# Graph layer with edge messages, linear attention and routed expert feed-forward

A Trainium2 kernel in raw Bass, and a series of changes to it. Each change is traced through the code, then its result is given.

The kernel normalises 50 tiles of 128 node rows, then runs 50 key turns and 50 query turns, and finishes with a gate, an expert feed-forward over 116 tiles and a combining pass. In a key turn TensorE projects a tile and adds key moments into open sums in PSUM, and in a query turn it multiplies query products with those moments. Each of these 100 turns also handles one block of eight groups of 128 edges: GpSimd gathers rows, TensorE forms messages, ScalarE evacuates them and GpSimd scatter-adds them to DRAM. Many working buffers come in pairs chosen by the parity `k`. Every engine has its own instruction stream, and counting semaphores such as `s_msg`, `s_evac`, `s_tr` and `s_qn`, some raised in advance by `sem_inc`, order the streams.

## The inputs

The reference program's inputs, by name, type and shape:

~~~text
x: float32 [6250, 256]
src: int32 [100000]
dst: int32 [100000]
edge_weight: float32 [100000]
L0_mix_Wqkv: float32 [768, 256]
L0_mix_bqkv: float32 [768]
L0_mix_Wproj: float32 [256, 256]
L0_mix_bproj: float32 [256]
L0_mix_temperature: float32 [1, 8, 1, 1]
L0_ffn_gate_w: float32 [256, 16]
L0_ffn_gate_b: float32 [16]
L0_ffn_w1: float32 [16, 256, 512]
L0_ffn_b1: float32 [16, 512]
L0_ffn_w2: float32 [16, 512, 256]
L0_ffn_b2: float32 [16, 256]
L0_ffn_gamma: float32 [256]
L0_ffn_beta: float32 [256]
~~~

## The kernel

This version passes the check below. Parts that the changes do not touch are left out, as marked.

~~~python
from contextlib import ExitStack
import concourse.bass as bass
from concourse import mybir
ALU = mybir.AluOpType
ACT = mybir.ActivationFunctionType
AX = mybir.AxisListType
F32 = mybir.dt.float32
I32 = mybir.dt.int32
U32 = mybir.dt.uint32
P = 128
N = 6250
E = 100000
C = 256
H, D = 8, 32
X = 16
F = 512
FC = F // P
NT = 50
NP = NT * P
EB = 8
NB = 2 * NT
assert NT * P >= N and NB * EB * P >= E
DW = 48
VH = D + 1
KC = 4
NACC = 2
AR = NP + P
SCALE = float(D) ** 0.25
EPS_N = 1e-12
EPS_LN = 1e-5
U = 5
NU = NT // U
R = NP + P
FT = 116
FTL = FT + 4
assert FT >= (2 * NP + X * (P - 1)) // P
ZR = X * R + 20 * P
def program(nc, x, srcT, dstT, wT, wqkvT, bqkv, wprojT, bproj, temp, gate_w, gate_b, w1, b1T, w2, b2,
            gamma, beta, out):
    with ExitStack() as ctx:
        def sb(name, shape, dt=F32):
            return ctx.enter_context(nc.sbuf_tensor(name, shape, dt))
        def sem(name):
            return ctx.enter_context(nc.semaphore(name))
        def sems(name, n):
            return [sem(f"{name}{i}") for i in range(n)]
        ds = bass.ds
        def window(t, offset, dims):
            a = t
            return bass.AP(tensor=a.tensor, offset=a.offset + offset, ap=[list(a.ap[0])] + dims)
        xn_dram = nc.dram_tensor("xn_dram", [NP, C], F32).ap()
        acc_dram = [nc.dram_tensor(f"acc_dram{k}", [AR, C], F32).ap() for k in range(NACC)]
        z_dram = nc.dram_tensor("z_dram", [ZR, C], F32).ap()
        y_dram = nc.dram_tensor("y_dram", [FT * P, C], F32).ap()
# ... lines 55 to 190 left out
        bank = [ctx.enter_context(nc.psum_tensor(f"bank{k}", [P, 512], F32)) for k in range(4)]
        bqk = ctx.enter_context(nc.psum_tensor("bqk", [P, 1024], F32))
        b6 = ctx.enter_context(nc.psum_tensor("b6", [P, 512], F32))
        b7 = ctx.enter_context(nc.psum_tensor("b7", [P, 512], F32))
# ... lines 195 to 197 left out
        def chunk_out(c):
            return bank[c // 15][:, (c % 15) * VH:(c % 15 + 1) * VH]
# ... lines 200 to 287 left out
        NCONST = 21
        NCLOAD = 16 * 8
        QI = 9
# ... lines 291 to 293 left out
            def load_x(i, k):
                u = 2 * i + k
                sp.dma_start(rows[:, ds(u * U, U), :],
                             x[ds(u * U * P, U * P), :].rearrange("(u p) c -> p u c", p=P)).then_inc(s_xin[k], 16)
# ... lines 298 to 317 left out
            def load_xr(i, k):
                sp.dma_start(xin[k], x[ds((2 * i + k) * P, P), :]).then_inc(s_xr[k], 16)
# ... lines 320 to 349 left out
            def load_tile(t, k):
                row = sp.value_load(rowI[0:1, ds(t, 1)], min_val=0, max_val=ZR - P)
                ex = sp.value_load(expI[0:1, ds(t, 1)], min_val=0, max_val=X - 1)
                sp.dma_start(zt[k], z_dram[ds(row, P), :]).then_inc(s_ztin[k], 16)
                sp.dma_start(b2t[k], bass.AP(tensor=b2.tensor, offset=b2.offset + ex * C, ap=[[0, P], [1, C]])).then_inc(s_b2in[k], 16)
# ... lines 355 to 379 left out
        def _(pool):
            n = [0]
            def done(ins):
                n[0] += 1
                ins.then_inc(s_const, 1)
            def masked(t, pattern, op, base, cm, fill, also=None):
                pool.wait_ge(s_const, n[0])
                done(pool.affine_select(out=t, in_=t, pattern=pattern, compare_op=op, fill=fill, base=base,
                                        channel_multiplier=cm))
            pool.memset(zero, 0.0).then_inc(s_zero, 1)
            done(pool.memset(ident[:], 0.0))
            done(pool.memset(upper[:], 1.0))
            done(pool.memset(lower, 1.0))
            done(pool.memset(ones[:], 1.0))
# ... lines 394 to 397 left out
            done(pool.memset(eps[:], EPS_LN))
            done(pool.iota(iota16[:], [[1, X]], base=0, channel_multiplier=0, allow_small_or_imprecise_dtypes=True))
            done(pool.iota(base16[:], [[R, X]], base=0, channel_multiplier=0, allow_small_or_imprecise_dtypes=True))
            done(pool.iota(dummy, [[0, 1]], base=NP, channel_multiplier=1, allow_small_or_imprecise_dtypes=True))
            masked(ident[:], [[-1, P]], ALU.not_equal, 0, 1, 1.0)
            masked(upper[:], [[1, P]], ALU.is_gt, 0, -1, 0.0)
            masked(lower, [[-1, P]], ALU.is_gt, 0, 1, 0.0)
            masked(mask_l, [[-D, 4], [0, VH]], ALU.is_ge, 0, 1, 0.0)
# ... lines 406 to 411 left out
            def gather(b, j, k):
                pool.wait_ge(s_msg, EB * b + j + 1)
                pool.sem_inc(s_here, 1)
                pool.indirect_dma_start(out=gx[j], out_offset=None, in_=xn_dram,
                                        in_offset=bass.IndirectOffsetOnAxis(ap=dstb[k][:, j:j + 1], axis=0)
                                        ).then_inc(s_gath[j], 16)
            def scatter(b, j, k, first=False):
                pool.wait_ge(s_evac, 4 * b + j // 2 + 5)
                if j >= 2:
                    pool.wait_ge(s_scat[j - 2], 16 * b + 16)
                elif not first:
                    pool.wait_ge(s_scat[j + 6], 16 * b)
                pool.sem_inc(s_here, 1)
                pool.indirect_dma_start(out=acc_dram[j % 2], in_=msg[:, j, :],
                                        out_offset=bass.IndirectOffsetOnAxis(ap=idxb[k][:, j:j + 1], axis=0),
                                        in_offset=None, compute_op=ALU.add).then_inc(s_scat[j], 16)
            def turn(b, k, first=False):
                pool.wait_ge(s_prep, b + 2)
                for j in range(EB):
                    gather(b + 1, j, 1 - k)
                    if j == 0:
                        pool.wait_ge(s_idx, b + 1)
                    scatter(b, j, k, first)
            pool.wait_ge(s_xnst, 16 * NU)
            pool.wait_ge(s_prep, 1)
            for j in range(EB):
                gather(0, j, 0)
            pool.wait_ge(s_zeroed, 16 * EB)
            turn(0, 0, first=True)
            turn(1, 1)
            with pool.Fori(1, NB // 2 - 1) as i:
                turn(2 * i, 0)
                turn(2 * i + 1, 1)
            turn(NB - 2, 0)
            pool.wait_ge(s_idx, NB)
            for j in range(EB):
                scatter(NB - 1, j, 1)
            with pool.Fori(0, NU // 2) as i:
                for k in range(2):
                    pool.wait_ge(s_idxz, 2 * i + k + 1)
# ... lines 452 to 459 left out
            pool.memset(zeros, 0.0).then_inc(s_dz, 1)
            pool.iota(thr, [[P, NT]], base=0, channel_multiplier=0, allow_small_or_imprecise_dtypes=True).then_inc(s_dz, 1)
            pool.iota(tau, [[1, FTL]], base=0, channel_multiplier=0, allow_small_or_imprecise_dtypes=True).then_inc(s_dz, 1)
            pool.wait_ge(s_tail, 16 * (20 + X) + 1)
            with pool.Fori(0, NU // 2) as i:
                for k in range(2):
                    pool.wait_ge(s_idxc, 2 * i + k + 1)
# ... lines 467 to 473 left out
        def _(act):
# ... lines 475 to 481 left out
            act.dma_start(b1c[:], b1T).then_inc(s_cload, 16)
            act.sem_inc(s_evac, 4)
            act.sem_inc(s_qq, 3)
            act.sem_inc(f_zTe, 2)
            act.sem_inc(f_hTe, 2)
            act.wait_ge(s_const, NCONST)
            act.wait_ge(s_cload, NCLOAD)
            def answer(q, out_, in_, func, **kw):
                act.wait_ge(s_ask, q + 1)
                act.activation(out_, in_, func, **kw).then_inc(s_act, 1)
            with act.Fori(0, NU) as u:
                answer(u, std5[:], mv[:, ds(u * U, U), 1:2].rearrange("p u o -> p (u o)"), ACT.Sqrt, bias=eps[:])
            def evac(b, q):
                act.wait_ge(s_msg, EB * b + 2 * q + 2 + EB)
                if not (isinstance(b, int) and b == 0):
                    for j in (2 * q, 2 * q + 1):
                        act.wait_ge(s_scat[j], 16 * b)
                act.activation(msg[:, 2 * q:2 * q + 2, :], ps_msg, ACT.Copy).then_inc(s_evac, 1)
            def key_turn(s, k):
                act.activation(xst[k], rows[:, ds(s, 1), :].rearrange("p o c -> p (o c)"), ACT.Copy).then_inc(s_xst, 1)
                act.wait_ge(s_xTp, s + 1)
                act.activation(xT[k], ps_xT.rearrange("p (c n) -> p c n", c=2), ACT.Copy).then_inc(s_xT, 1)
                act.wait_ge(s_bias, s + 2)
                act.activation(sq, qkvb[:, 0:2 * C], ACT.Square).then_inc(s_sq, 1)
                act.wait_ge(s_acc, s + 1)
                act.activation(v1[k][:, :, 1:VH], qkvb[:, 2 * C:3 * C].rearrange("p (h d) -> p h d", h=H), ACT.Copy,
                               scale=rscale[:, ds(s, 1)])
                act.activation(v1[k][:, :, 0:1], ones[:, 0:H].unsqueeze(2), ACT.Copy,
                               scale=rscale[:, ds(s, 1)]).then_inc(s_v1, 1)
                evac(s, 0)
                evac(s, 1)
                answer(NU + s, nrm, ss, ACT.Sqrt)
                evac(s, 2)
                evac(s, 3)
            act.wait_ge(s_xn, NU)
            key_turn(0, 0)
            key_turn(1, 1)
            with act.Fori(1, NT // 2) as i:
                key_turn(2 * i, 0)
                key_turn(2 * i + 1, 1)
            def query_turn(s, k):
                q = rows[:, ds(s, 1), :].rearrange("p o (h d) -> p (o h) d", h=H)
                act.activation(kc[k].rearrange("p (h d) -> p h d", h=H), q, ACT.Copy)
                act.activation(kd[k][:, :, 0:D], q, ACT.Copy)
                act.activation(kd[k][:, :, D:DW], q[:, :, 0:16], ACT.Copy).then_inc(s_qd, 1)
                for m in range(QI):
                    act.wait_ge(s_qtr, QI * s + m + 1)
                    act.wait_ge(s_yi, QI * s + m + 1)
                    w = 3 if m == 0 else KC
                    act.activation(qq[m % 3][:, 0:w, :], bank[m % 3][:, 0:w * P].rearrange("p (g n) -> p g n", g=w),
                                   ACT.Copy).then_inc(s_qq, 1)
                evac(NT + s, 0)
                evac(NT + s, 1)
                act.wait_ge(s_oTp, s + 1)
                act.activation(oT[k], ps_oT.rearrange("p (c n) -> p c n", c=2), ACT.Copy).then_inc(s_oT, 1)
                evac(NT + s, 2)
                evac(NT + s, 3)
            act.wait_ge(s_mom, 1)
            with act.Fori(0, NT // 2) as i:
                query_turn(2 * i, 0)
                query_turn(2 * i + 1, 1)
            with act.Fori(0, NU // 2) as i:
                for k in range(2):
                    u = 2 * i + k
                    answer(NU + NT + 2 * u, std5[:], mv[:, ds(u * U, U), 1:2].rearrange("p u o -> p (u o)"),
                           ACT.Sqrt, bias=eps[:])
                    act.wait_ge(s_ask, NU + NT + 2 * u + 2)
                    for j in range(U):
# ... lines 550 to 552 left out
                    for j in range(U):
                        act.wait_ge(s_zTp, u * U + j + 1)
                        act.activation(zT[j % 2][:], ps_zT[j % 2].rearrange("p (c n) -> p c n", c=2),
                                       ACT.Copy).then_inc(s_zT, 1)
            na = NU + NT + NU
            nq = NU + NT + 2 * NU
            act.wait_ge(s_ask, nq + 1)
            act.activation(topv[:, :, 1], topv[:, :, 1], ACT.Exp).then_inc(s_act, 1)
            def evac_zT(t, k):
                act.wait_ge(f_zT, t + 1)
                act.activation(zT[k % 2][:], ps_zT[k % 2].rearrange("p (c n) -> p c n", c=2), ACT.Copy).then_inc(f_zTe, 1)
            act.wait_ge(s_tab, 1)
            evac_zT(0, 0)
            evac_zT(1, 1)
            with act.Fori(0, FT // 4) as i:
                for k in range(4):
                    t = 4 * i + k
# ... lines 570 to 575 left out
                    evac_zT(t + 2, k)
            with act.Fori(0, NU // 2) as i:
                for k in range(2):
                    u = 2 * i + k
# ... lines 580 to 585 left out
                    a.then_inc(s_zc, 1)
                    answer(q0 + 1, std5[:], mvc[:, :, 1], ACT.Sqrt, bias=eps[:])
                    act.wait_ge(s_ask, q0 + 3)
                    for j in range(U):
# ... lines 590 to 593 left out
        def _(v):
            n = [0]
            base = [0]
            def mark(ins):
                n[0] += 1
                ins.then_inc(s_dve, 1)
            def join():
                v.wait_ge(s_dve, base[0] + n[0])
            def link(ins):
                mark(ins)
                join()
            def loop(first, last, body):
                start = base[0] + n[0]
                per = body_steps[body]
                with v.Fori(first, last) as i:
                    base[0], n[0] = start + (i - first) * per, 0
                    body(i, False)
                    assert n[0] == per, n[0]
                base[0], n[0] = start + (last - first) * per, 0
            def flat(a):
                return a.rearrange("p o c -> p (o c)")
            def tile(t):
                return flat(rows[:, ds(t, 1), :])
# ... lines 617 to 626 left out
            def row_stats(row, mv_of, r, q):
                for j in range(U):
                    mark(v.bn_stats(st[:, j, :], row(j)))
                join()
                v.sem_inc(s_here, 1)
                for j in range(U):
                    mark(v.bn_aggr(mv5[:, j, :], st[:, j, :]))
                join()
                link(v.tensor_copy(mv_of, mv5[:]))
                v.sem_inc(s_ask, 1)
                v.wait_ge(s_act, q + 1)
                link(v.reciprocal(r, std5[:]))
            def norm_pair(i, first):
                for k in range(2):
                    u = 2 * i + k
                    v.wait_ge(s_xin[k], 16 * (i + 1))
                    row_stats(lambda j: tile(u * U + j), mv[:, ds(u * U, U), :],
                              rstd[:, ds(u * U, U)], u)
                    for j in range(U):
                        t = u * U + j
                        a = v.tensor_scalar(tile(t), tile(t), flat(mv[:, ds(t, 1), 0:1]), rstd[:, ds(t, 1)],
                                            ALU.subtract, ALU.mult)
                    a.then_inc(s_xn, 1)
            def prep(b, k):
                v.wait_ge(s_msg, EB * b)
                mark(v.tensor_copy(srcb[k], flat(srcI[:, ds(b, 1), :])))
                mark(v.tensor_copy(wb[k], flat(wE[:, ds(b, 1), :])))
                v.tensor_copy(dstb[k][:], flat(dstI[:, ds(b, 1), :])).then_inc(s_prep, 1)
            def equal(b, j, k):
                if j % 4 == 0:
                    v.wait_ge(s_tr, 2 * b + j // 4 + 1)
                v.wait_ge(s_msg, EB * b + j + 1)
                v.wait_ge(s_d, EB * b + j + 1)
                v.tensor_scalar(wd[j], ps_src[:, j % 4, :], srcb[k][:, j:j + 1], wb[k][:, j:j + 1],
                                ALU.is_equal, ALU.mult)
                v.scalar_tensor_tensor(out=junk[j % 4], in0=ps_src[:, j % 4, :], scalar=srcb[k][:, j:j + 1], in1=lower,
                                       op0=ALU.is_equal, op1=ALU.mult, accum_out=cnt[:, j:j + 1]).then_inc(s_d, 1)
            def scatter_rows(b, k):
                v.wait_ge(s_d, EB * b + EB + 4)
                link(v.tensor_scalar(dup, cnt, 1.0, None, ALU.min))
                link(v.tensor_scalar(ddd, srcb[k], dummy[:, 0:1], -1.0, ALU.subtract, ALU.mult))
                link(v.tensor_tensor(ddd, ddd, dup, ALU.mult))
                v.wait_ge(s_evac, 4 * b + 4)
                v.tensor_tensor(idxb[k][:], srcb[k], ddd, ALU.add).then_inc(s_idx, 1)
            def shifted(k, h):
                return v.tensor_tensor(kk[k][:, h], window(kd[k], h * DW, [[0, 16], [1, D]]),
                                       window(kd[k], h * DW, [[1, 16], [1, D]]), ALU.mult)
            def shift16(k):
                return v.tensor_tensor(k16[k].rearrange("p (h i) -> p h i", h=H), kd[k][:, :, 0:16], kd[k][:, :, 16:32],
                                       ALU.mult)
            def key_pair(i, first):
                for k in range(2):
                    s = 2 * i + k
                    for j in range(4):
                        equal(s, j, k)
                    v.wait_ge(s_qkv, s + 1)
                    if not (first and k == 0):
                        v.wait_ge(s_v1, s)
                    v.tensor_tensor(qkvb, bqk[:, 0:3 * C], bqkv_b, ALU.add).then_inc(s_bias, 1)
                    v.wait_ge(s_sq, s + 1)
                    link(v.tensor_reduce(ss, sq.rearrange("p (g d) -> p g d", d=D), AX.X, ALU.add))
                    link(v.scalar_tensor_tensor(out=ss, in0=ss, scalar=1e-30, in1=ssc, op0=ALU.max, op1=ALU.mult))
                    v.sem_inc(s_ask, 1)
                    for j in range(4, EB):
                        equal(s, j, k)
                    v.wait_ge(s_act, NU + s + 1)
                    link(v.tensor_scalar(nrm, nrm, EPS_N, None, ALU.max))
                    link(v.reciprocal(rn, nrm))
                    link(v.tensor_tensor(rn, rn, fac, ALU.mult))
                    qh = qkvb[:, 0:C].rearrange("p (h d) -> p h d", h=H)
                    kh = qkvb[:, C:2 * C].rearrange("p (h d) -> p h d", h=H)
                    rq = rn[:, 0:H].unsqueeze(2)
                    rk_ = rn[:, H:2 * H].unsqueeze(2)
                    v.wait_ge(s_acc, s + 1)
                    mark(v.tensor_tensor(kc[k].rearrange("p (h d) -> p h d", h=H), kh, rk_.broadcast_to([P, H, D]), ALU.mult))
                    mark(v.tensor_tensor(kd[k][:, :, 0:D], kh, rk_.broadcast_to([P, H, D]), ALU.mult))
                    link(v.tensor_tensor(kd[k][:, :, D:DW], kh[:, :, 0:16], rk_.broadcast_to([P, H, 16]), ALU.mult))
                    v.tensor_tensor(tile(s).rearrange("p (h d) -> p h d", h=H), qh, rq.broadcast_to([P, H, D]), ALU.mult)
                    for h in range(H):
                        shifted(k, h)
                    shift16(k).then_inc(s_kk, 1)
                    scatter_rows(s, k)
                    prep(s + 1, 1 - k)
                    join()
            def query_pair(i, first):
                for k in range(2):
                    s = 2 * i + k
                    v.wait_ge(s_qd, s + 1)
                    shift16(k).then_inc(s_qn, 1)
                    for h in range(H):
                        shifted(k, h).then_inc(s_qn, 1)
                    for j in range(4):
                        equal(NT + s, j, k)
                    v.wait_ge(s_yi, QI * s + QI + 3)
                    link(v.tensor_tensor(yb.rearrange("p h e -> p (h e)"), ps_y, m0, ALU.add))
                    link(v.reciprocal(yr, yb[:, :, 0]))
                    v.tensor_tensor(on[k].rearrange("p (h d) -> p h d", h=H), yb[:, :, 1:VH],
                                    yr.unsqueeze(2).broadcast_to([P, H, D]), ALU.mult).then_inc(s_on, 1)
                    for j in range(4, EB):
                        equal(NT + s, j, k)
                    scatter_rows(NT + s, k)
                    prep(NT + s + 1, 1 - k)
                    v.wait_ge(s_pr, s + 1)
                    v.wait_ge(s_xr[k], 16 * (i + 1))
                    link(v.tensor_tensor(pr, ps_pr, bproj_b, ALU.add))
                    v.tensor_tensor(tile(s), pr, xin[k], ALU.add).then_inc(s_x1, 1)
            def gate_pair(i, first):
                for k in range(2):
                    u = 2 * i + k
                    mine = rows[:, ds(u * U, U), :]
                    v.wait_ge(s_accl, 32 * (u + 1))
                    link(v.tensor_tensor(mine, mine, accb[:, 0], ALU.add))
                    link(v.tensor_tensor(mine, mine, accb[:, 1], ALU.add))
                    v.sem_inc(s_bx, 1)
                    row_stats(lambda j: tile(u * U + j), mv[:, ds(u * U, U), :],
                              rstd[:, ds(u * U, U)], NU + NT + u)
                    link(v.scalar_tensor_tensor(out=nbias[:, ds(u * U, U)],
                                                in0=mv[:, ds(u * U, U), 0:1].rearrange("p u o -> p (u o)"), scalar=-1.0,
                                                in1=rstd[:, ds(u * U, U)], op0=ALU.mult, op1=ALU.mult))
                    if not first:
                        v.wait_ge(s_zsc[k], 160 * i)
                    v.sem_inc(s_ask, 1)
# ... lines 749 to 766 left out
                    join()
                    link(v.tensor_tensor(cc, oh[0][:], oh[1][:], ALU.add))
                    v.sem_inc(s_cc, 1)
                    mark(v.tensor_reduce(csum[:], cc.rearrange("p u e -> p e u"), AX.X, ALU.add))
                    v.wait_ge(s_rk, u + 1)
                    join()
                    mark(v.tensor_tensor(crun[:], crun[:], csum[:], ALU.add))
                    link(v.tensor_tensor(rk, ps_rk.rearrange("p (u e) -> p u e", u=U),
                                         base16[:].unsqueeze(1).broadcast_to([P, U, X]), ALU.add))
                    for m in range(2):
# ... lines 777 to 781 left out
            def combine_pair(i, first):
                for k in range(2):
# ... lines 784 to 787 left out
                    for m in range(2):
# ... lines 789 to 792 left out
                        join()
                    if not (isinstance(i, int) and i == NU // 2 - 1):
                        v.tensor_copy(idxz[k][:], posT[:, ds((u + 2) * U, U), :]).then_inc(s_idxc, 1)
                    row_stats(lambda j: zc[k][:, j, :], mvc, rc, NU + NT + NU + 1 + u)
# ... lines 797 to 800 left out
                    link(v.tensor_tensor(fn, fn, gamma_b.unsqueeze(1).broadcast_to([P, U, C]), ALU.mult))
                    if not first:
                        v.wait_ge(s_ost[k], 16 * i)
                    link(v.tensor_tensor(fc[k], fn, beta_b.unsqueeze(1).broadcast_to([P, U, C]), ALU.add))
# ... lines 805 to 815 left out
            v.wait_ge(s_zeroed, 16 * EB)
            prep(0, 0)
            join()
            key_pair(0, True)
            loop(1, NT // 2, key_pair)
            v.wait_ge(s_acc, NT + 2)
# ... lines 822 to 834 left out
            loop(0, NT // 2, query_pair)
            gate_pair(0, True)
            loop(1, NU // 2, gate_pair)
            join()
# ... lines 839 to 873 left out
            def copy_h(t, k):
                v.wait_ge(f_h, t + 1)
                v.tensor_copy(hs[k % 2], ps_h[k % 2][:]).then_inc(f_hs, 1)
            def expert_four(i, first):
                for k in range(4):
                    t = 4 * i + k
                    copy_h(t + 1, k + 1)
                    v.wait_ge(f_y, t + 1)
                    v.wait_ge(s_b2in[k], 16 * (i + 1))
                    if not first:
                        v.wait_ge(s_yst[k], 16 * i)
                    v.tensor_tensor(yo[k], ps_y2[k % 2], b2t[k], ALU.add).then_inc(f_yo, 1)
            body_steps[expert_four] = 0
            copy_h(0, 0)
            expert_four(0, True)
            loop(1, FT // 4, expert_four)
            v.wait_ge(s_gb, 32)
            for k in range(2):
                v.tensor_copy(idxz[k][:], posT[:, k * U:(k + 1) * U, :]).then_inc(s_idxc, 1)
            combine_pair(0, True)
            loop(1, NU // 2 - 1, combine_pair)
            combine_pair(NU // 2 - 1, False)
        @block.tensor
        def _(pe):
            pe.sem_inc(s_msg, EB)
            pe.sem_inc(s_acc, 2)
            pe.sem_inc(s_yi, 3)
            pe.wait_ge(s_const, NCONST)
            pe.wait_ge(s_cload, NCLOAD)
            def turn_src(b, g, k):
                pe.wait_ge(s_d, EB * b + 4 * g + 4)
                for j in range(4):
                    a = pe.transpose(ps_src[:, j, :], srcb[k][:, 4 * g + j:4 * g + j + 1].broadcast_to([P, P]), ident[:])
                a.then_inc(s_tr, 1)
            def message(b, q):
                pe.wait_ge(s_evac, 4 * b + q + 4)
                for j in (2 * q, 2 * q + 1):
                    pe.wait_ge(s_d, EB * b + j + 5)
                    pe.wait_ge(s_gath[j], 16 * (b + 1))
                    pe.matmul(ps_msg[:, j % 2, :], wd[j], gx[j], start=True, stop=True).then_inc(s_msg, 1)
            def moments(s, k, part_, first=False):
                started = set() if first else {0, 1, 2, 3}
                def add(b, out_, lhsT, rhs):
                    a = pe.matmul(out_, lhsT, rhs, start=b not in started, stop=False, skip_group_check=True)
                    started.add(b)
                    return a
# ... lines 920 to 922 left out
                for h in ((0, 1), (2, 3, 4), (5, 6, 7))[part_]:
                    for g in range(KC):
                        c = h * KC + g
                        if first and c in (4 * 2, 4 * 5) and c // 15 == (c - 1) // 15:
                            started.add(c // 15)
                        add(c // 15, chunk_out(c), kk[k][:, h, 4 * g:4 * g + 4, :].rearrange("p s i -> p (s i)"), v1[k][:, h, :])
                if part_ == 2:
                    va = v1[k].rearrange("p h e -> p (h e)")
                    for g in range(2):
                        cols = va[:, W4 * g:W4 * (g + 1)]
                        add(2, sum_k[g], kc[k][:, g * P:(g + 1) * P], cols)
                        add(3, sum_16[g], k16[k], cols)
                        a = add(2 if g == 0 else 3, sum_v[g], ones[:], cols)
                    a.then_inc(s_acc, 1)
            def key_turn(s, k, first=False, second=False):
                turn_src(s, 0, k)
                pe.wait_ge(s_xst, s + 1)
                pe.wait_ge(s_bias, s + 1)
                for c in range(2):
                    a = pe.transpose(ps_xT[:, c * P:(c + 1) * P], xst[k][:, c * P:(c + 1) * P], ident[:])
                a.then_inc(s_xTp, 1)
                pe.wait_ge(s_xT, s + 1)
                for lo, hi in ((0, 512), (512, 3 * C)):
                    for c in range(2):
                        a = pe.matmul(bqk[:, lo:hi], xT[k][:, c, :], wqkv[:, c, lo:hi], start=(c == 0), stop=(c == 1))
                a.then_inc(s_qkv, 1)
                message(s, 0)
                if not first:
                    moments(s - 1, 1 - k, 0, second)
                message(s, 1)
                turn_src(s, 1, k)
                if not first:
                    moments(s - 1, 1 - k, 1, second)
                message(s, 2)
                if not first:
                    moments(s - 1, 1 - k, 2, second)
                message(s, 3)
            pe.wait_ge(s_prep, 1)
            key_turn(0, 0, first=True)
            pe.wait_ge(s_prep, 2)
            key_turn(1, 1, second=True)
            with pe.Fori(1, NT // 2) as i:
                for k in range(2):
                    s = 2 * i + k
                    pe.wait_ge(s_prep, s + 1)
                    key_turn(s, k)
            for part_ in range(3):
                moments(NT - 1, 1, part_)
            pe.wait_ge(s_mom, 1)
            def query_item(s, m, k):
                pe.wait_ge(s_qq, QI * s + m + 1)
                pe.wait_ge(s_qn, QI * s + m + 1)
                if m == 0:
                    parts = [k16[k], kc[k][:, 0:P], kc[k][:, P:2 * P]]
                else:
                    parts = [kk[k][:, m - 1, 4 * g:4 * g + 4, :].rearrange("p s i -> p (s i)") for g in range(KC)]
                for g, src in enumerate(parts):
                    a = pe.transpose(bank[m % 3][:, g * P:(g + 1) * P], src, ident[:])
                a.then_inc(s_qtr, 1)
            def sum_item(s, m, k):
                pe.wait_ge(s_qq, QI * s + m + 4)
                if m == 0:
                    pe.matmul(ps_y, qq[0][:, 0, :], m16, start=True, stop=False, skip_group_check=True)
                    for g in range(2):
                        a = pe.matmul(ps_y[:, W4 * g:W4 * (g + 1)], qq[0][:, 1 + g, :], m1[:, g, :], start=False, stop=False,
                                      skip_group_check=True)
                else:
                    h = m - 1
                    for g in range(KC):
                        a = pe.matmul(ps_y[:, VH * h:VH * (h + 1)], qq[m % 3][:, g, :], m2[:, KC * h + g, :], start=False,
                                      stop=(m == QI - 1 and g == KC - 1), skip_group_check=True)
                a.then_inc(s_yi, 1)
            with pe.Fori(0, NT // 2) as i:
                for k in range(2):
                    s = 2 * i + k
                    pe.wait_ge(s_qd, s + 1)
                    for m in range(QI):
                        query_item(s, m, k)
                        if m >= 2:
                            sum_item(s, m - 2, k)
                    sum_item(s, QI - 2, k)
                    sum_item(s, QI - 1, k)
                    pe.wait_ge(s_prep, NT + s + 1)
                    turn_src(NT + s, 0, k)
                    message(NT + s, 0)
                    message(NT + s, 1)
                    turn_src(NT + s, 1, k)
                    pe.wait_ge(s_on, s + 1)
                    for c in range(2):
                        a = pe.transpose(ps_oT[:, c * P:(c + 1) * P], on[k][:, c * P:(c + 1) * P], ident[:])
                    a.then_inc(s_oTp, 1)
                    message(NT + s, 2)
                    message(NT + s, 3)
                    pe.wait_ge(s_oT, s + 1)
                    for c in range(2):
                        a = pe.matmul(ps_pr, oT[k][:, c, :], wproj[:, c, :], start=(c == 0), stop=(c == 1))
                    a.then_inc(s_pr, 1)
            with pe.Fori(0, NU // 2) as i:
                for k in range(2):
                    u = 2 * i + k
                    for j in range(U):
                        pe.wait_ge(s_z, u * U + j + 1)
                        for c in range(2):
                            a = pe.transpose(ps_zT[j % 2][:, c * P:(c + 1) * P], zt5[k][:, j, c * P:(c + 1) * P], ident[:])
                        a.then_inc(s_zTp, 1)
                        pe.wait_ge(s_zT, u * U + j + 1)
                        for c in range(2):
                            a = pe.matmul(ps_lg[:, j * X:(j + 1) * X], zT[j % 2][:, c, :], gw[:, c, :], start=(c == 0),
                                          stop=(c == 1))
                    a.then_inc(s_lg, 1)
                    pe.wait_ge(s_cc, u + 1)
                    pe.matmul(ps_rk, upper[:], cc.rearrange("p u e -> p (u e)"), start=True, stop=False,
                              skip_group_check=True)
                    a = pe.matmul(ps_rk.rearrange("p (u e) -> p u e", u=U), ones[:],
                                  crun[:].unsqueeze(1).broadcast_to([P, U, X]), start=False, stop=False, skip_group_check=True)
                    for j in range(U - 1):
                        later = U - 1 - j
                        a = pe.matmul(ps_rk[:, (j + 1) * X:U * X].rearrange("p (u e) -> p u e", u=later), ones[:],
                                      cc[:, j:j + 1, :].broadcast_to([P, later, X]), start=False, stop=(j == U - 2),
                                      skip_group_check=True)
                    a.then_inc(s_rk, 1)
            pe.wait_ge(s_cc, NU + 1)
            pe.matmul(ps_cnt, ones[:], crun[:], start=True, stop=True).then_inc(s_cnt, 1)
            def turn_z(t, k):
                pe.transpose(ps_zT[k % 2][:, 0:P], zt[k % 4][:, 0:P], ident[:])
                pe.transpose(ps_zT[k % 2][:, P:2 * P], zt[k % 4][:, P:2 * P], ident[:]).then_inc(f_zT, 1)
            def hidden(t, k):
                ex = pe.value_load(expI[0:1, ds(t, 1)], min_val=0, max_val=X - 1)
                pe.wait_ge(f_zTe, t + 3)
                for c in range(2):
                    a = pe.matmul(ps_h[k % 2][:], zT[k % 2][:, c, :], w1s[:, ds(ex, 1), c, :].rearrange("p o f -> p (o f)"),
                                  start=(c == 0), stop=(c == 1))
                a.then_inc(f_h, 1)
# ... lines 1056 to 1060 left out
            hidden(0, 0)
            with pe.Fori(0, FT // 4) as i:
                for k in range(4):
                    t = 4 * i + k
# ... lines 1065 to 1079 left out
def kernel(x, src, dst, edge_weight, L0_mix_Wqkv, L0_mix_bqkv, L0_mix_Wproj, L0_mix_bproj, L0_mix_temperature,
           L0_ffn_gate_w, L0_ffn_gate_b, L0_ffn_w1, L0_ffn_b1, L0_ffn_w2, L0_ffn_b2, L0_ffn_gamma, L0_ffn_beta):
    import numpy as np
    import concourse.bacc as bacc
    from concourse.bass_utils import run_bass_kernel_spmd
    def edges(a):
        a = np.asarray(a)
        full = np.zeros(((NB + 1) * EB * P,), a.dtype)
        full[:E] = a
        return np.ascontiguousarray(full.reshape(-1, P).T)
# ... lines 1090 to 1100 left out
    }
    nc = bacc.Bacc("TRN2", target_bir_lowering=False, num_devices=1)
    args = [nc.dram_tensor(k, a.shape, mybir.dt.from_np(a.dtype), kind="ExternalInput").ap() for k, a in arrays.items()]
    args.append(nc.dram_tensor("y_out", (NP, C), F32, kind="ExternalOutput").ap())
# ... lines 1105 to 1108 left out
~~~

## The check

Each version is built for the chip and then run in the instruction-level simulator with its race detector on. The run must end, and the outputs must be finite and agree with the reference within bounds. A version can fail by a data race (a PSUM bank conflict among them), a semaphore race, a deadlock, NaN or inf, wrong values, a read of memory that it has not written, or a refusal by the build. The simulator fills memory that was never written with NaN and refuses most reads of bytes that still belong to an earlier tile.

## Change 1, to the kernel above

This one passes the check and is taken as given; some later changes start from it.

~~~diff
--- before.py
+++ after.py
@@ -648,7 +648,8 @@
                                             ALU.subtract, ALU.mult)
                     a.then_inc(s_xn, 1)
             def prep(b, k):
-                v.wait_ge(s_msg, EB * b)
+                if not (isinstance(b, int) and b == 0):
+                    v.wait_ge(s_msg, EB * b)
                 mark(v.tensor_copy(srcb[k], flat(srcI[:, ds(b, 1), :])))
                 mark(v.tensor_copy(wb[k], flat(wE[:, ds(b, 1), :])))
                 v.tensor_copy(dstb[k][:], flat(dstI[:, ds(b, 1), :])).then_inc(s_prep, 1)
~~~

## Change 2, to the kernel above

~~~diff
--- before.py
+++ after.py
@@ -497,33 +497,43 @@
                     for j in (2 * q, 2 * q + 1):
                         act.wait_ge(s_scat[j], 16 * b)
                 act.activation(msg[:, 2 * q:2 * q + 2, :], ps_msg, ACT.Copy).then_inc(s_evac, 1)
-            def key_turn(s, k):
+            def still_xn(s, k):
                 act.activation(xst[k], rows[:, ds(s, 1), :].rearrange("p o c -> p (o c)"), ACT.Copy).then_inc(s_xst, 1)
+            def evac_xT(s, k):
                 act.wait_ge(s_xTp, s + 1)
                 act.activation(xT[k], ps_xT.rearrange("p (c n) -> p c n", c=2), ACT.Copy).then_inc(s_xT, 1)
+            def key_turn(s, k, last=False):
+                if not last:
+                    still_xn(s + 1, 1 - k)
                 act.wait_ge(s_bias, s + 2)
                 act.activation(sq, qkvb[:, 0:2 * C], ACT.Square).then_inc(s_sq, 1)
+                answer(NU + s, nrm, ss, ACT.Sqrt)
                 act.wait_ge(s_acc, s + 1)
                 act.activation(v1[k][:, :, 1:VH], qkvb[:, 2 * C:3 * C].rearrange("p (h d) -> p h d", h=H), ACT.Copy,
                                scale=rscale[:, ds(s, 1)])
                 act.activation(v1[k][:, :, 0:1], ones[:, 0:H].unsqueeze(2), ACT.Copy,
                                scale=rscale[:, ds(s, 1)]).then_inc(s_v1, 1)
                 evac(s, 0)
-                evac(s, 1)
-                answer(NU + s, nrm, ss, ACT.Sqrt)
-                evac(s, 2)
-                evac(s, 3)
+                if not last:
+                    evac_xT(s + 1, 1 - k)
+                for q in range(1, 4):
+                    evac(s, q)
             act.wait_ge(s_xn, NU)
+            still_xn(0, 0)
+            evac_xT(0, 0)
             key_turn(0, 0)
             key_turn(1, 1)
-            with act.Fori(1, NT // 2) as i:
+            with act.Fori(1, NT // 2 - 1) as i:
                 key_turn(2 * i, 0)
                 key_turn(2 * i + 1, 1)
-            def query_turn(s, k):
+            key_turn(NT - 2, 0)
+            key_turn(NT - 1, 1, last=True)
+            def repeat_q(s, k):
                 q = rows[:, ds(s, 1), :].rearrange("p o (h d) -> p (o h) d", h=H)
-                act.activation(kc[k].rearrange("p (h d) -> p h d", h=H), q, ACT.Copy)
                 act.activation(kd[k][:, :, 0:D], q, ACT.Copy)
-                act.activation(kd[k][:, :, D:DW], q[:, :, 0:16], ACT.Copy).then_inc(s_qd, 1)
+                act.activation(kd[k][:, :, D:DW], q[:, :, 0:16], ACT.Copy)
+                act.activation(kc[k].rearrange("p (h d) -> p h d", h=H), q, ACT.Copy).then_inc(s_qd, 1)
+            def query_turn(s, k, last=False):
                 for m in range(QI):
                     act.wait_ge(s_qtr, QI * s + m + 1)
                     act.wait_ge(s_yi, QI * s + m + 1)
~~~

ScalarE's key turn now copies the next tile into `xst` early, answers the square root sooner and evacuates the next `xT` after `evac(s, 0)`, and the query copies move into `repeat_q`. Two things are to be checked: whether the `s_xTp` count awaited in `evac_xT(s + 1, 1 - k)` is reachable before `evac(s, 1)`, and whether each query tile gets its `kc` and `kd` copies and `s_qd` increment.

TensorE adds to `s_xTp` once per key tile, and `key_turn(s + 1, ...)` reaches that increment only after `message(s, 3)`. `message` waits for `s_evac` at `4 * b + q + 4`; the count starts at 4 by `act.sem_inc(s_evac, 4)` and grows by one per `evac`.

Take `s` = 0. `evac(0, 0)` raises `s_evac` to 5, which admits `message(0, 1)`. ScalarE then stands in `evac_xT(1, 1)`, asking `s_xTp` for 2 while tile 0 has made it 1. TensorE stands in `message(0, 2)`, asking `s_evac` for 6. The increment from 5 to 6 is that of `evac(0, 1)`, which follows `evac_xT(1, 1)` in ScalarE's stream. Each engine waits for the other, so the count is not reachable and the kernel deadlocks.

The query copies and `then_inc(s_qd, 1)` now stand in `repeat_q`. After its key turns ScalarE executes `act.wait_ge(s_mom, 1)` and a loop that calls only `query_turn`, whose first wait is on `s_qtr`. TensorE's `pe.wait_ge(s_qd, s + 1)` thus lacks its increment. This second fault belongs to the query phase, and key tile 0 stops first.

Verdict: it deadlocks.

Result: the version deadlocked.

~~~text
DeadlockException: Deadlock detected!
simulate(): machine quiescent with 14 timeline(s) still parked — deadlock:
  Core 0: ACT waits for PE, PE waits for ACT.
  The program has branches, so an instruction said to be still to come may never run.
  Core 0: ACT is stuck at I-1496 (Activation, kernel.py:504): s_xTp (Sem135) is 1 and must be >= 2. PE I-4772 (Matmult, kernel.py:952) would add 1, but comes 15 instructions after I-4751, where PE is stuck; 2 more instructions would add to it.
  Core 0: PE is stuck at I-4751 (Event
~~~

## Change 3, on top of change 1

~~~diff
--- before.py
+++ after.py
@@ -712,21 +712,27 @@
             def query_pair(i, first):
                 for k in range(2):
                     s = 2 * i + k
-                    v.wait_ge(s_qd, s + 1)
-                    shift16(k).then_inc(s_qn, 1)
-                    for h in range(H):
-                        shifted(k, h).then_inc(s_qn, 1)
+                    last = isinstance(s, int) and s == NT - 1
+                    def next_heads(a, b):
+                        if not last:
+                            for h in range(a, b):
+                                shifted(1 - k, h).then_inc(s_qn, 1)
                     for j in range(4):
                         equal(NT + s, j, k)
+                    prep(NT + s + 1, 1 - k)
+                    for j in range(4, EB):
+                        equal(NT + s, j, k)
+                    scatter_rows(NT + s, k)
+                    if not last:
+                        v.wait_ge(s_qd, s + 2)
+                        shift16(1 - k).then_inc(s_qn, 1)
+                    next_heads(0, 3)
                     v.wait_ge(s_yi, QI * s + QI + 3)
                     link(v.tensor_tensor(yb.rearrange("p h e -> p (h e)"), ps_y, m0, ALU.add))
                     link(v.reciprocal(yr, yb[:, :, 0]))
                     v.tensor_tensor(on[k].rearrange("p (h d) -> p h d", h=H), yb[:, :, 1:VH],
                                     yr.unsqueeze(2).broadcast_to([P, H, D]), ALU.mult).then_inc(s_on, 1)
-                    for j in range(4, EB):
-                        equal(NT + s, j, k)
-                    scatter_rows(NT + s, k)
-                    prep(NT + s + 1, 1 - k)
+                    next_heads(3, 7)
                     v.wait_ge(s_pr, s + 1)
                     v.wait_ge(s_xr[k], 16 * (i + 1))
                     link(v.tensor_tensor(pr, ps_pr, bproj_b, ALU.add))
~~~

VectorE's query turn now forms the next tile's shifted products instead of its own, and runs `prep`, the remaining `equal` calls and `scatter_rows` before the `s_yi` wait. Two things are to be checked: whether `v.wait_ge(s_qd, s + 2)` can be met in every turn that `loop` runs, and whether each tile's products and `QI` increments of `s_qn` are produced before `query_item` needs them.

`loop(0, NT // 2, query_pair)` passes the variable of `v.Fori`, so `s` is an expression, `isinstance(s, int)` is false and `last` is false in all 50 turns. ScalarE's `query_turn` adds one to `s_qd` per tile, 50 over its loop. Turn 49 asks for 51, which those increments do not reach.

An earlier fault lies at the second place. Fifty key turns with two `turn_src` calls each leave `s_tr` at 100. VectorE's turn 0 opens with `equal(NT + s, j, k)`, which asks for 2 * 50 + 0 + 1 = 101. TensorE supplies that from `turn_src(NT + s, 0, k)`, behind all nine `query_item` calls of tile 0. The first of these asks `s_qn` for 1. VectorE's first increment of `s_qn` in turn 0 is `shift16(1 - k).then_inc(s_qn, 1)`, behind all eight `equal` calls. VectorE waits for TensorE and TensorE for VectorE: a deadlock.

That product also belongs to tile 1, and `next_heads(0, 3)` with `next_heads(3, 7)` brings a turn to 8 increments against `QI` = 9. These faults lie behind the first `equal`, so the circle stops the run first.

Verdict: it deadlocks.

Result: the version deadlocked.

~~~text
DeadlockException: Deadlock detected!
simulate(): machine quiescent with 11 timeline(s) still parked — deadlock:
  Core 0: DVE waits for PE, PE waits for DVE.
  The program has branches, so an instruction said to be still to come may never run.
  Core 0: DVE is stuck at I-6221 (FusedRegOps, just before kernel.py:661): s_tr (Sem113) is 100 and must be >= 101. PE I-5256 (Matmult, kernel.py:913) would add 1, but comes 94 instructions after I-5126, where PE is stuck; 3 more instructions would add to it.
  Core 0: PE is stuck at I-5126 (Matmult, kernel.py:987): s_qn (Sem146) is 0 and must be >= 1. DVE I-3358 (TensorTensor, kernel.py:676) would add 1, but comes 50 instructions after I-6221, where DVE is stuck; 15 more instructions would add to it.
[cut]
~~~

## Change 4, on top of change 1

~~~diff
--- before.py
+++ after.py
@@ -996,23 +996,24 @@
             with pe.Fori(0, NT // 2) as i:
                 for k in range(2):
                     s = 2 * i + k
-                    pe.wait_ge(s_qd, s + 1)
+                    pe.wait_ge(s_prep, NT + s + 1)
+                    turn_src(NT + s, 0, k)
                     for m in range(QI):
                         query_item(s, m, k)
                         if m >= 2:
                             sum_item(s, m - 2, k)
+                        if m == 3:
+                            message(NT + s, 0)
+                            turn_src(NT + s, 1, k)
+                        if m == 6:
+                            message(NT + s, 1)
                     sum_item(s, QI - 2, k)
                     sum_item(s, QI - 1, k)
-                    pe.wait_ge(s_prep, NT + s + 1)
-                    turn_src(NT + s, 0, k)
-                    message(NT + s, 0)
-                    message(NT + s, 1)
-                    turn_src(NT + s, 1, k)
+                    message(NT + s, 2)
                     pe.wait_ge(s_on, s + 1)
                     for c in range(2):
                         a = pe.transpose(ps_oT[:, c * P:(c + 1) * P], on[k][:, c * P:(c + 1) * P], ident[:])
                     a.then_inc(s_oTp, 1)
-                    message(NT + s, 2)
                     message(NT + s, 3)
                     pe.wait_ge(s_oT, s + 1)
                     for c in range(2):
~~~

TensorE's query turn now issues the first `turn_src` before the query items, the second and the first two `message` calls among them, and `message(NT + s, 2)` before the wait on `s_on`. Two things are to be checked: whether the open sums in `ps_y` survive the interleaved writes to `ps_msg` and `ps_src`, and whether the `s_evac` count that `message(NT + s, 1)` awaits is reachable when item 6 has been issued.

For tile 0, `sum_item` 0 opens `ps_y` with `start=True` at item 2, and `message(NT + s, 0)` and `turn_src(NT + s, 1, k)` follow at item 3. The PSUM page limits what a starting matmul clears to the written bits of its own bank and quadrants, so survival is a matter of bank placement. VectorE reads `ps_y` only once `s_yi` reaches 12. From its initial 3, the five sums issued through item 6 bring it to 8, so nothing reads `ps_y` before the next place is met.

There, `s_evac` stands at 4 + 4 * 50 = 204 after the key turns. `message(NT + s, 0)` asks for 204 and passes; `message(NT + s, 1)` asks for 4 * 50 + 1 + 4 = 205. The missing increment is that of `evac(NT + s, 0)`, which ScalarE's `query_turn` issues after all nine passes of `for m in range(QI):`.

Items 0 to 6 have raised `s_qtr` to 7. ScalarE's pass 7 asks for 8, which `query_item` 7 supplies, behind `message(NT + s, 1)` in TensorE's stream. TensorE waits for ScalarE's evacuation and ScalarE for TensorE's transposes, so the kernel deadlocks.

Verdict: it deadlocks.

Result: the version deadlocked.

~~~text
DeadlockException: Deadlock detected!
simulate(): machine quiescent with 6 timeline(s) still parked — deadlock:
  Core 0: PE waits for ACT, ACT waits for PE.
  The program has branches, so an instruction said to be still to come may never run.
  Core 0: PE is stuck at I-5242 (RegisterAlu, just before kernel.py:914): s_evac (Sem116) is 204 and must be >= 205. ACT I-1720 (Activation, kernel.py:499) would add 1, but comes 8 instructions after I-1702, where ACT is stuck; 7 more instructions would add to it.
  Core 0: ACT is stuck at I-1702 (EventSemaphore, just before kernel.py:531): s_qtr (Sem145) is 7 and must be >= 8. PE I-5139 (Matmult, kernel.py:981) adds 1 on each pass of its loop, and PE is stuck in that loop at I-5242; 17 more instructions would add to it.
[cut]
~~~
